# A change to a kernel

A Trainium2 kernel in raw Bass for eight cores. Each change is traced through the code before it is run; then its result is given, and at the end why.

## The inputs

From the reference program:

~~~python
kernel_name = 'mk_sandwich_d1_jaxref_1024_ee0b01'
def setup_inputs(seed: int = 0):
    np.random.seed(seed)
    _w = jnp.asarray
    def _L0_attn_setup():
        import jax, jax.numpy as jnp
        import numpy as np
        DIM = 1024
        def _circ_conv(x, key):
            D = x.shape[-1]
            return jnp.fft.irfft(jnp.fft.rfft(x, axis=-1) * jnp.fft.rfft(key), n=D, axis=-1)
        def _circ_corr(x, key):
            D = x.shape[-1]
            return jnp.fft.irfft(jnp.fft.rfft(x, axis=-1) * jnp.conj(jnp.fft.rfft(key)), n=D, axis=-1)
        key = jax.random.key(seed)
        k0, k1, k2 = jax.random.split(key, 3)
        B, T, D = (4, 2048, DIM)
        x = jax.random.normal(k0, (B, T, D), dtype=jnp.float32)
        bind_key = jax.random.normal(k1, (D,), dtype=jnp.float32) * 0.02
        unbind_key = jax.random.normal(k2, (D,), dtype=jnp.float32) * 0.02
        gate = jnp.ones((1,), dtype=jnp.float32)
        decay = jnp.asarray(0.9, dtype=jnp.float32)
        return {'x': x, 'bind_key': bind_key, 'unbind_key': unbind_key, 'gate': gate, 'decay': decay}
    _L0_attn_in = _L0_attn_setup()
    def _L0_ffn_setup():
        import jax, jax.numpy as jnp
        import numpy as np
        DIM = 1024
        HIDDEN = 3072
        SCALE = 1.0 / 127.0
        def _dequant(w_int, dtype):
            return w_int.astype(dtype) * jnp.asarray(SCALE, dtype)
        key = jax.random.key(seed)
        k_x, k_g, k_u, k_d = jax.random.split(key, 4)
        x = jax.random.normal(k_x, (4, 2048, DIM), dtype=jnp.float32)
        w_gate = jax.random.randint(k_g, (HIDDEN, DIM), -127, 128, dtype=jnp.int32)
        w_up = jax.random.randint(k_u, (HIDDEN, DIM), -127, 128, dtype=jnp.int32)
        w_down = jax.random.randint(k_d, (DIM, HIDDEN), -127, 128, dtype=jnp.int32)
        return {'x': x, 'w_gate': w_gate, 'w_up': w_up, 'w_down': w_down}
    _L0_ffn_in = _L0_ffn_setup()
    _d = {
        "L0_attn_x": _L0_attn_in["x"],
        "L0_attn_bind_key": _L0_attn_in["bind_key"],
        "L0_attn_unbind_key": _L0_attn_in["unbind_key"],
        "L0_attn_gate": _L0_attn_in["gate"],
        "L0_attn_decay": _L0_attn_in["decay"],
        "L0_ffn_w_gate": _L0_ffn_in["w_gate"],
        "L0_ffn_w_up": _L0_ffn_in["w_up"],
        "L0_ffn_w_down": _L0_ffn_in["w_down"],
    }
    _x0 = _d["L0_attn_x"]
    _d["L0_attn_x"] = jax.random.normal(jax.random.fold_in(jax.random.key(seed), 1), (8, 2048, 1024), dtype=_x0.dtype)
    del _x0
    return _d
~~~

## The kernel

This version passes the check below. Lines that stand in the diff are not repeated here, as marked.

~~~python
import numpy as np
from contextlib import ExitStack
import concourse.bass as bass
import concourse.mybir as mybir
from concourse.bass_utils import run_bass_kernel_spmd
F32 = mybir.dt.float32
F16 = mybir.dt.float16
BF16 = mybir.dt.bfloat16
I32 = mybir.dt.int32
AF = mybir.ActivationFunctionType
ALU = mybir.AluOpType
TN = 16
ND = 8
NH = 24
NSLOT = 3
EPS = 1e-5
INV_D = 1.0 / 1024.0
INV127 = 1.0 / 127.0
class Prog:
    def __init__(self, nc, es):
        self.nc, self.es = nc, es
        self.q = {k: [] for k in ("tensor", "vector", "scalar", "gpsimd", "sync")}
        self.sem, self.val, self.seen = {}, {}, {}
        for k in ("tensor", "vector", "scalar", "gpsimd"):
            self.new_sem(k)
    def new_sem(self, name):
        self.sem[name] = self.es.enter_context(self.nc.semaphore("s_" + name))
        self.val[name] = 0
    def wait(self, eng, *toks):
        for tok in toks:
            if tok is None:
                continue
            if isinstance(tok, list):
                self.wait(eng, *tok)
                continue
            name, v = tok
            if self.seen.get((eng, name), 0) >= v:
                continue
            self.seen[(eng, name)] = v
            self.q[eng].append(lambda e, s=self.sem[name], v=v: e.wait_ge(s, v))
    def put(self, eng, fn, *toks, sig=True):
        self.wait(eng, *toks)
        if not sig:
            self.q[eng].append(fn)
            return None
        self.val[eng] += 1
        self.q[eng].append(lambda e, f=fn, s=self.sem[eng]: f(e).then_inc(s, 1))
        return (eng, self.val[eng])
    def dma(self, eng, out, in_, name, *toks):
        if name not in self.sem:
            self.new_sem(name)
        self.wait(eng, *toks)
        self.val[name] += 16
        self.q[eng].append(lambda e, o=out, i=in_, s=self.sem[name]: e.dma_start(out=o, in_=i).then_inc(s, 16))
        return (name, self.val[name])
# ... lines 56 to 64 stand in the diff
    wdt = nc.dram_tensor("wdt", [128, NH * 1024], I32, kind="ExternalInput")
    out = nc.dram_tensor("out", [TN, 128, 1024], F32, kind="ExternalOutput")
    es = ExitStack()
    P = Prog(nc, es)
    top = [16512]
    def at(name, cols, dt, nbytes, off=None):
        if off is None:
            off = top[0]
            top[0] += (nbytes + 31) // 32 * 32
        return nc.alloc_sbuf_tensor_at(name, [128, cols], dt, offset=off), off
    X = [at(f"x{t}", 1024, F32, 4096)[0] for t in range(TN)]
    X2T, _ = at("x2t", 8192, BF16, 16384)
    H, HOFF = [], []
    for e in range(NH):
        h, o = at(f"h{e}", 1024, BF16, 2048)
        H.append(h)
        HOFF.append(o)
    WD, _ = at("wd", NH * 1024, BF16, NH * 2048)
    WGU, WOFF = [], []
    for i in range(NSLOT):
        wt, o = at(f"wgu{i}", 2048, BF16, 4096)
        WGU.append(wt)
        WOFF.append(o)
    V = [at(f"v{i}", 1024, F32, 4096)[0] for i in range(2)]
    X2S, _ = at("x2s", 1024, BF16, 2048)
    SIL = [at(f"sil{i}", 512, BF16, 1024)[0] for i in range(2)]
    G, _ = at("g", 1408, BF16, 2816)
    PW, _ = at("pw", 512, F32, 2048)
    L, _ = at("l", 512, F16, 1024)
    IDN, _ = at("idn", 128, BF16, 256)
    STA, _ = at("sta", 12 * 8, F32, 48 * 8)
# ... lines 96 to 111 stand in the diff
    X2S1, _ = at("x2s1", 1024, BF16, 2048, HOFF[4])
    ps = lambda n, cols, dt: es.enter_context(nc.psum_tensor(n, [128, cols], dt))
# ... lines 114 to 148 stand in the diff
    sq = [None] * TN
    lna = [None] * TN
    x1 = [None] * TN
    c2 = [None] * TN
    sqx = [None] * TN
    ln2 = [None] * TN
# ... lines 155 to 202 stand in the diff
            off = (512 * fc - 128 * a) % 1024
# ... lines 204 to 210 stand in the diff
            retr[t], ln1[t], x1[t - 2] if t >= 2 else None)
# ... lines 212 to 240 stand in the diff
            lna[t], sq[t])
# ... lines 242 to 254 stand in the diff
        old = (x2t[t - 2] if t >= 2 else None) if t < 8 else (x2t[t - 1] if t > 8 else sqx[15])
        x2[t] = P.put("scalar", lambda e: e.activation(
            x2_buf(t)[:], X[t][:], AF.Identity, bias=NB3[:, t:t + 1], scale=R3[:, t:t + 1]), ln2[t], old)
    def x2t_mm(t):
        for d in range(ND):
            x2t[t] = P.put("tensor", lambda e, d=d: e.transpose(
                PT[:, 128 * d:128 * d + 128], x2_buf(t)[:, 128 * d:128 * d + 128], IDN[:]),
                x2[t], ld_idn, free["pt"], sig=(d == ND - 1))
    def evt_op(t, eng, *toks):
        dst = X2T[:].rearrange("p (d t) -> p d t", d=ND)[:, :, 128 * (t % 8):128 * (t % 8) + 128]
        src = PT[:].rearrange("p (d t) -> p d t", d=ND)
        if eng == "scalar":
            evt[t] = P.put("scalar", lambda e: e.activation(dst, src, AF.Identity, bias=0.0, scale=1.0), x2t[t], *toks)
        else:
            evt[t] = P.put("vector", lambda e: e.tensor_copy(dst, src), x2t[t], *toks)
        free["pt"] = evt[t]
    wload = [None] * NH
# ... lines 272 to 279 stand in the diff
    SR = [(PA, 0, "pa0"), (PA, 1, "pa1"), (PS, 0, "ps")]
    def sbank(i):
# ... lines 282 to 359 stand in the diff
                yield e, c
# ... lines 361 to 416 stand in the diff
    def down(hf, tl):
        t = 8 * hf + tl
        pair, keys = dnp[tl % 3]
        c = tl // 4
        ends = []
        for fc in range(2):
            for e in range(NH):
                tok = P.put("tensor", lambda e_, fc=fc, e=e: e_.matmul(
                    pair[:, 512 * fc:512 * fc + 512], H[e][:, 128 * tl:128 * tl + 128],
                    WD[:, 1024 * e + 512 * fc:1024 * e + 512 * fc + 512], start=(e == 0), stop=(e == NH - 1)),
                    ht[(hf, e, c)], wd_tok[e // 4], [free[k] for k in keys], sig=(e == NH - 1))
            ends.append(tok)
            if hf == 0 and fc == 0:
                x2t_mm(8 + tl)
                evt_op(8 + tl, "scalar", dn_start)
        dn_end[(hf, tl)] = ends[1]
        P.put("vector", lambda e: e.bn_stats(STA[:, 12 * (t % 8):12 * (t % 8) + 6], pair[:, 0:512]), ends[0], sig=False)
# ... lines 434 to 462 stand in the diff
        down(1, tl)
    P.wait("sync", store)
    with nc.Block() as block:
        @block.sync
        def _(e):
            for f in P.q["sync"]:
                f(e)
        @block.gpsimd
        def _(e):
            for f in P.q["gpsimd"]:
                f(e)
        @block.vector
        def _(e):
            for f in P.q["vector"]:
                f(e)
        @block.scalar
        def _(e):
            for f in P.q["scalar"]:
                f(e)
        @block.tensor
        def _(e):
            for f in P.q["tensor"]:
                f(e)
    es.close()
    return nc
def kernel(L0_attn_x, L0_attn_bind_key, L0_attn_unbind_key, L0_attn_gate, L0_attn_decay,
           L0_ffn_w_gate, L0_ffn_w_up, L0_ffn_w_down):
    x = np.ascontiguousarray(np.asarray(L0_attn_x), dtype=np.float32)
    b = np.asarray(L0_attn_bind_key)
    u = np.asarray(L0_attn_unbind_key)
    gate = np.asarray(L0_attn_gate).reshape(1)
    decay = np.asarray(L0_attn_decay).reshape(())
    wg = np.asarray(L0_ffn_w_gate)
# ... lines 496 to 506 stand in the diff
    wgt = wg.reshape(NH, 128, ND, 128).transpose(0, 3, 2, 1).reshape(NH, 128, 1024)
    wut = wu.reshape(NH, 128, ND, 128).transpose(0, 3, 2, 1).reshape(NH, 128, 1024)
    wgu_h = np.ascontiguousarray(np.concatenate([wgt, wut], axis=2))
    wdt = np.ascontiguousarray(wd.T.reshape(NH, 128, 1024).transpose(1, 0, 2).reshape(128, NH * 1024))
    nc = build_nc()
# ... lines 512 to 518 stand in the diff
    return np.stack([res.results[c]["out"].reshape(2048, 1024) for c in range(8)], axis=0)
~~~

## The check

Each version is built for the chip and then run in the instruction-level simulator with its race detector on. The run must end, and the outputs must be finite and agree with the reference within bounds. A version can fail by a data race, a semaphore race, a deadlock, NaN or inf, wrong values, a read of memory that it has not written, or a refusal by the build. The simulator fills memory that was never written with NaN and refuses most reads of bytes that still belong to an earlier tile.

## Change 1, to the kernel above

~~~diff
--- before.py
+++ after.py
@@ -56,9 +56,9 @@
 def build_nc():
     nc = bass.Bass("TRN2", target_bir_lowering=False)
     xin = nc.dram_tensor("xin", [TN, 128, 1024], F32, kind="ExternalInput")
-    hbi = nc.dram_tensor("hbi", [128, 1920], F32, kind="ExternalInput")
-    hui = nc.dram_tensor("hui", [128, 1024], F32, kind="ExternalInput")
-    csti = nc.dram_tensor("csti", [128, 1536], F16, kind="ExternalInput")
+    hki = nc.dram_tensor("hki", [128, 789], F32, kind="ExternalInput")
+    csti = nc.dram_tensor("csti", [128, 640], F16, kind="ExternalInput")
+    cspi = nc.dram_tensor("cspi", [128, 512], F16, kind="ExternalInput")
     idni = nc.dram_tensor("idni", [128, 128], BF16, kind="ExternalInput")
     scai = nc.dram_tensor("scai", [128, 2], F32, kind="ExternalInput")
     wgu = nc.dram_tensor("wgu", [NH, 128, 2048], I32, kind="ExternalInput")
@@ -96,16 +96,17 @@
     MV, _ = at("mv", 2 * TN, F32, 8 * TN)
     col = lambda n, w=TN: at(n, w, F32, 4 * w)[0]
     SCA, SIG, LND, S8 = col("sca", 2), col("sig", 1), col("lnd", 1), col("s8", 8)
-    NHF, Z = col("nhf", 1), col("z", 1)
-    R1, NMX, NB1 = col("r1"), col("nmx"), col("nb1")
-    SV, SQV, R2, C2 = col("sv"), col("sqv"), col("r2"), col("c2")
+    Z, NHF = col("z", 1), col("nhf", 1)
+    R1, NB1, NB1S, NMXS = col("r1"), col("nb1"), col("nb1s"), col("nmxs")
+    SV, SQV, R2, NC2 = col("sv"), col("sqv"), col("r2"), col("nc2")
     SX, SQX, R3, NB3 = col("sx"), col("sqx"), col("r3"), col("nb3")
-    TA, TB, TC = col("ta"), col("tb"), col("tc")
+    MA, TA, MB, TB, GF = col("ma"), col("ta"), col("mb"), col("tb"), col("gf")
     assert top[0] <= 229368, top[0]
     LF, _ = at("lf", 512, F32, 2048, HOFF[0])
-    CST, _ = at("cst", 1536, F16, 3072, HOFF[1])
-    HB, _ = at("hb", 1920, BF16, 3840, WOFF[1])
-    HU, _ = at("hu", 1024, BF16, 2048, WOFF[2])
+    CST, _ = at("cst", 640, F16, 1280, HOFF[1])
+    CSP, _ = at("csp", 512, F16, 1024, HOFF[2])
+    HK, _ = at("hk", 789, BF16, 1578, HOFF[3])
+    WARM, _ = at("warm", 512, BF16, 1024, HOFF[5])
     XH = [[at(f"xh{c}_{i}", 1024, F16, 2048, HOFF[b + i])[0] for i in range(4)] for c, b in enumerate((20, 12, 20, 20))]
     ZT = [at(f"zt{c}", 4096, BF16, 8192, HOFF[b])[0] for c, b in enumerate((16, 8, 16, 16))]
     JNK = [at(f"jnk{i}", 1024, BF16, 2048, HOFF[6 + i])[0] for i in range(2)]
@@ -114,35 +115,44 @@
     PA, PB, PC = ps("pa", 1024, F32), ps("pb", 1024, F32), ps("pc", 1024, F32)
     PS = ps("psc", 512, F32)
     PT = ps("pt", 1024, BF16)
+    ld_hk = P.dma("gpsimd", HK[:], hki[:, :], "hk")
+    ld_sca = P.dma("scalar", SCA[:], scai[:, :], "sca")
     ld_cst = P.dma("scalar", CST[:], csti[:, :], "cst")
-    ld_sca = P.dma("scalar", SCA[:], scai[:, :], "sca")
     ld_idn = P.dma("scalar", IDN[:], idni[:, :], "idn")
-    ld_hu = P.dma("gpsimd", HU[:], hui[:, :], "hu")
-    ld_hb = P.dma("gpsimd", HB[:], hbi[:, :], "hb")
-    ld_x = [P.dma("sync", X[t][:], xin[t, :, :], f"x{t}") for t in range(TN)]
+    ld_csp = P.dma("scalar", CSP[:], cspi[:, :], "csp")
+    ld_x = []
+    for t in range(TN):
+        ld_x.append(P.dma("sync", X[t][:], xin[t, :, :], f"x{t}", ld_x[t - 3] if t >= 3 else None))
+    ms_w = P.put("vector", lambda e: e.memset(WARM[:], 0.0))
     ms_nh = P.put("gpsimd", lambda e: e.memset(NHF[:], -0.5))
     ms_z = P.put("vector", lambda e: e.memset(Z[:], 0.0))
+    free = {n: None for n in ("pa0", "pa1", "pb0", "pb1", "pc", "ps", "pt")}
+    def warm(n):
+        for i in range(n):
+            free["pb0"] = P.put("tensor", lambda e: e.matmul(
+                PB[:, 0:512], WARM[:, 0:128], WARM[:], start=True, stop=True), ms_w, sig=(i == n - 1))
     t = P.put("scalar", lambda e: e.activation(SIG[:], SCA[:, 0:1], AF.Sigmoid, bias=Z[:], scale=1.0), ld_sca, ms_z)
     t = P.put("vector", lambda e: e.tensor_scalar(SIG[:], SIG[:], 1e-18, None, ALU.max), t)
     t = P.put("scalar", lambda e: e.activation(LND[:], SIG[:], AF.Ln, bias=Z[:], scale=1.0), t)
-    t = P.put("scalar", lambda e: e.activation(LF[:], CST[:, 0:512], AF.Exp, bias=Z[:], scale=LND[:]), t, ld_cst)
-    tk_pw = P.put("scalar", lambda e: e.activation(PW[:], CST[:, 512:1024], AF.Exp, bias=Z[:], scale=LND[:]))
-    tk_l = P.put("vector", lambda e: e.tensor_tensor(L[:], LF[:], CST[:, 1024:1536], ALU.mult), t)
-    t = None
+    tk_lf = P.put("scalar", lambda e: e.activation(LF[:], CST[:, 0:512], AF.Exp, bias=Z[:], scale=LND[:]), t, ld_cst)
+    warm(10)
     for fc in range(2):
         for a in range(ND):
-            t = P.put("tensor", lambda e, fc=fc, a=a: e.matmul(
-                PC[:, 512 * fc:512 * fc + 512], HU[:, 128 * a:128 * a + 128],
-                HB[:, 128 * a + 512 * fc:128 * a + 512 * fc + 512], start=(a == 0), stop=(a == ND - 1)),
-                ld_hu, ld_hb, sig=(a == ND - 1))
-    pe_g = t
+            pe_g = P.put("tensor", lambda e, fc=fc, a=a: e.matmul(
+                PC[:, 512 * fc:512 * fc + 512], HK[:, 135 * fc + a:135 * fc + a + 128],
+                HK[:, 270 + a:270 + a + 512], start=(a == 0), stop=(a == ND - 1)),
+                ld_hk, sig=(a == ND - 1))
+    warm(10)
     P.put("scalar", lambda e: e.activation(G[:, 0:1024], PC[:], AF.Identity, bias=0.0, scale=SCA[:, 1:2]), pe_g)
     tk_g = P.put("scalar", lambda e: e.activation(G[:, 1024:1408], PC[:, 0:384], AF.Identity, bias=0.0, scale=SCA[:, 1:2]))
+    free["pc"] = tk_g
     st = [None] * TN
     ln1 = [None] * TN
+    ln1s = [None] * TN
     xh = [None] * TN
     scan = [[None] * ND for _ in range(4)]
     zt = [[None] * ND for _ in range(4)]
+    zt0 = None
     s8 = [None] * 4
     retr = [None] * TN
     vv = [None] * TN
@@ -155,48 +165,74 @@
     x2 = [None] * TN
     x2t = [None] * TN
     evt = [None] * TN
-    free = {n: None for n in ("pa0", "pa1", "pb0", "pb1", "pc", "ps", "pt")}
-    free["pc"] = tk_g
     def ln_stats(t):
         P.put("vector", lambda e: e.bn_stats(STA[:, 12 * (t % 8):12 * (t % 8) + 6], X[t][:, 0:512]), ld_x[t], sig=False)
         a = P.put("vector", lambda e: e.bn_stats(STA[:, 12 * (t % 8) + 6:12 * (t % 8) + 12], X[t][:, 512:1024]))
         st[t] = P.put("vector", lambda e: e.bn_aggr(MV[:, 2 * t:2 * t + 2], STA[:, 12 * (t % 8):12 * (t % 8) + 12]), a)
-    def power(dst, src, *toks):
-        return P.put("gpsimd", lambda e: e.tensor_tensor(dst, src, NHF[:], ALU.pow), *toks)
     def ts(dst, src, s1, s2, op0, op1, *toks):
         return P.put("gpsimd", lambda e: e.tensor_scalar(dst, src, s1, s2, op0, op1), *toks)
+    def rpow(dst, src, s1, op0, *toks):
+        a = ts(dst, src, s1, 1.0, op0, ALU.mult, *toks)
+        return P.put("gpsimd", lambda e: e.tensor_tensor(dst, dst, NHF[:], ALU.pow), ms_nh, a)
     def ln1_small(t):
         c = slice(t, t + 1)
-        a = ts(TA[:, c], MV[:, 2 * t + 1:2 * t + 2], EPS, 1.0, ALU.add, ALU.mult, st[t])
-        b = ts(NMX[:, c], MV[:, 2 * t:2 * t + 1], -1.0, 1.0, ALU.mult, ALU.mult)
-        a = power(R1[:, c], TA[:, c], a, ms_nh)
-        ln1[t] = ts(NB1[:, c], NMX[:, c], R1[:, c], 1.0, ALU.mult, ALU.mult, a, b)
-    def xhat(t):
+        a = rpow(R1[:, c], MV[:, 2 * t + 1:2 * t + 2], EPS, ALU.add, st[t])
+        ln1[t] = ts(NB1[:, c], MV[:, 2 * t:2 * t + 1], R1[:, c], -1.0, ALU.mult, ALU.mult, a)
+    def ln1_shift(t):
+        c = slice(t, t + 1)
+        ts(NMXS[:, c], MV[:, 2 * t:2 * t + 1], -1.0 / 32, 1.0, ALU.mult, ALU.mult)
+        ln1s[t] = ts(NB1S[:, c], NB1[:, c], 1.0 / 32, 1.0, ALU.mult, ALU.mult, ln1[t])
+    def xhat(t, eng="gpsimd"):
         ch, i = t // 4, t % 4
         old = scan[0][ND - 1] if ch == 2 else (scan[2][ND - 1] if ch == 3 else None)
-        xh[t] = P.put("gpsimd", lambda e: e.tensor_scalar(
-            XH[ch][i][:], X[t][:], R1[:, t:t + 1], NB1[:, t:t + 1], ALU.mult, ALU.add), ln1[t], old)
+        if eng == "scalar":
+            xh[t] = P.put("scalar", lambda e: e.activation(
+                XH[ch][i][:], X[t][:], AF.Identity, bias=NB1[:, t:t + 1], scale=R1[:, t:t + 1]), ln1[t], old)
+        else:
+            xh[t] = P.put("gpsimd", lambda e: e.tensor_scalar(
+                XH[ch][i][:], X[t][:], R1[:, t:t + 1], NB1[:, t:t + 1], ALU.mult, ALU.add), ln1[t], old)
     def scan_mm(ch, d, bank, key):
         for sg in range(4):
             scan[ch][d] = P.put("tensor", lambda e, sg=sg: e.matmul(
                 bank[:, 128 * sg:512], XH[ch][sg][:, 128 * d:128 * d + 128], L[:, 0:512 - 128 * sg],
                 start=(sg == 0), stop=(sg == 3), skip_group_check=True),
                 tk_l, xh[4 * ch + sg], free[key], sig=(sg == 3))
-    def scan_ev(ch, d, bank, key, eng="vector"):
+    def scan_ev(ch, d, bank, key):
         dst = ZT[ch][:, 512 * d:512 * d + 512]
         old = retr[3] if ch == 2 else (retr[11] if ch == 3 else None)
-        if ch == 0 and eng == "scalar":
-            zt[ch][d] = P.put("scalar", lambda e: e.activation(dst, bank[:], AF.Identity, bias=0.0, scale=1.0), scan[ch][d])
-        elif ch == 0:
-            zt[ch][d] = P.put("vector", lambda e: e.tensor_copy(dst, bank[:]), scan[ch][d])
-        else:
-            zt[ch][d] = P.put("vector", lambda e: e.scalar_tensor_tensor(
-                dst, PW[:], S8[:, d:d + 1], bank[:], ALU.mult, ALU.add), scan[ch][d], tk_pw, s8[ch - 1], old)
+        zt[ch][d] = P.put("vector", lambda e: e.scalar_tensor_tensor(
+            dst, PW[:], S8[:, d:d + 1], bank[:], ALU.mult, ALU.add), scan[ch][d], tk_pw, s8[ch - 1], old)
         free[key] = zt[ch][d]
         if d == ND - 1 and ch < 3:
-            s8[ch] = P.put("vector", lambda e: e.tensor_copy(
-                S8[:].rearrange("p (d o) -> p d o", o=1),
-                ZT[ch][:].rearrange("p (d t) -> p d t", d=ND)[:, :, 511:512]), zt[ch])
+            s8_op(ch, zt[ch])
+    def s8_op(ch, toks):
+        s8[ch] = P.put("vector", lambda e: e.tensor_copy(
+            S8[:].rearrange("p (d o) -> p d o", o=1),
+            ZT[ch][:].rearrange("p (d t) -> p d t", d=ND)[:, :, 511:512]), toks)
+    def scan_first():
+        for d in range(ND):
+            tok = P.put("tensor", lambda e, d=d: e.matmul(
+                PA[:, 128 * d:128 * d + 128], XH[0][0][:, 128 * d:128 * d + 128], L[:, 0:128],
+                start=True, stop=True), tk_l, xh[0], sig=(d == ND - 1))
+        z = P.put("scalar", lambda e: e.activation(
+            ZT[0][:].rearrange("p (d t) -> p d t", d=ND)[:, :, 0:128], PA[:].rearrange("p (d t) -> p d t", d=ND),
+            AF.Identity, bias=0.0, scale=1.0), tok)
+        free["pa0"] = free["pa1"] = z
+        return z
+    def scan_next(d, bank, key, eng):
+        for sg in range(4):
+            lo, off = (0, 128) if sg == 0 else (128 * sg - 128, 0)
+            tok = P.put("tensor", lambda e, sg=sg, lo=lo, off=off: e.matmul(
+                bank[:, lo:384], XH[0][sg][:, 128 * d:128 * d + 128], L[:, off:off + 384 - lo],
+                start=(sg == 0), stop=(sg == 3), skip_group_check=True),
+                tk_l, xh[sg], free[key], sig=(sg == 3))
+        scan[0][d] = tok
+        dst = ZT[0][:, 512 * d + 128:512 * d + 512]
+        if eng == "scalar":
+            zt[0][d] = P.put("scalar", lambda e: e.activation(dst, bank[:, 0:384], AF.Identity, bias=0.0, scale=1.0), tok)
+        else:
+            zt[0][d] = P.put("vector", lambda e: e.tensor_copy(dst, bank[:, 0:384]), tok)
+        free[key] = zt[0][d]
     def retr_mm(t, fc, pair, keys):
         ch, i = t // 4, t % 4
         for a in range(ND):
@@ -204,7 +240,7 @@
             retr[t] = P.put("tensor", lambda e, a=a, off=off: e.matmul(
                 pair[:, 512 * fc:512 * fc + 512], ZT[ch][:, 512 * a + 128 * i:512 * a + 128 * i + 128],
                 G[:, off:off + 512], start=(a == 0), stop=(a == ND - 1)),
-                zt[ch][a], tk_g, [free[k] for k in keys], sig=(a == ND - 1))
+                zt0 if t == 0 else zt[ch][a], tk_g, [free[k] for k in keys], sig=(a == ND - 1))
     def v_op(t, pair, keys):
         vv[t] = P.put("vector", lambda e: e.scalar_tensor_tensor(
             V[t % 2][:], X[t][:], R1[:, t:t + 1], pair[:], ALU.mult, ALU.add, accum_out=SV[:, t:t + 1]),
@@ -212,29 +248,21 @@
         for k in keys:
             free[k] = vv[t]
     jtok = [None, None, None]
+    jseq = []
     def junk(t):
         i = len(jseq) % 2 if t < 8 else 2
         jseq.append(i)
         return i, (JNK[i] if i < 2 else X2S)
-    jseq = []
     def sq_op(t):
         i, jnk = junk(t)
         jtok[i] = sq[t] = P.put("scalar", lambda e: e.activation(
-            jnk[:], V[t % 2][:], AF.Square, bias=NB1[:, t:t + 1], scale=1.0, accum_out=SQV[:, t:t + 1]),
-            vv[t], x2t[6] if t >= 8 else None, jtok[i])
-    def rstd_small(t, s, s2, shift, rdst, *toks):
+            jnk[:], V[t % 2][:], AF.Square, bias=NB1S[:, t:t + 1], scale=1.0 / 32, accum_out=SQV[:, t:t + 1]),
+            vv[t], ln1s[t], x2t[6] if t >= 8 else None, jtok[i])
+    def lna_small(t):
         c = slice(t, t + 1)
-        a = ts(TA[:, c], s[:, c], INV_D, shift[:, c], ALU.mult, ALU.add, *toks)
-        b = ts(TB[:, c], TA[:, c], TA[:, c], -1.0, ALU.mult, ALU.mult, a)
-        b = ts(TC[:, c], s2[:, c], INV_D, TB[:, c], ALU.mult, ALU.add, b)
-        b = ts(TC[:, c], TC[:, c], EPS, 1.0, ALU.add, ALU.mult, b)
-        return power(rdst[:, c], TC[:, c], b), a
-    def lna_small(t):
-        lna[t], _ = rstd_small(t, SV, SQV, NB1, R2, sq[t], vv[t])
-    def c2_small(t):
-        c = slice(t, t + 1)
-        a = ts(TB[:, c], SV[:, c], -INV_D, 1.0, ALU.mult, ALU.mult, lna[t])
-        c2[t] = ts(C2[:, c], TB[:, c], R2[:, c], 1.0, ALU.mult, ALU.mult, a)
+        a = ts(MA[:, c], SV[:, c], INV_D, NB1[:, c], ALU.mult, ALU.add, vv[t])
+        a = ts(TA[:, c], MA[:, c], MA[:, c], EPS, ALU.mult, ALU.subtract, a)
+        lna[t] = rpow(R2[:, c], SQV[:, c], TA[:, c], ALU.subtract, a, sq[t])
     def x1_op(t):
         x1[t] = P.put("vector", lambda e: e.scalar_tensor_tensor(
             X[t][:], V[t % 2][:], R2[:, t:t + 1], X[t][:], ALU.mult, ALU.add, accum_out=SX[:, t:t + 1]),
@@ -242,13 +270,14 @@
     def sqx_op(t):
         i, jnk = junk(t)
         jtok[i] = sqx[t] = P.put("scalar", lambda e: e.activation(
-            jnk[:], X[t][:], AF.Square, bias=NMX[:, t:t + 1], scale=1.0, accum_out=SQX[:, t:t + 1]), x1[t], jtok[i])
+            jnk[:], X[t][:], AF.Square, bias=NMXS[:, t:t + 1], scale=1.0 / 32, accum_out=SQX[:, t:t + 1]), x1[t], jtok[i])
     def ln2_small(t):
         c = slice(t, t + 1)
-        r, _ = rstd_small(t, SX, SQX, NMX, R3, sqx[t], c2[t])
-        r = ts(R3[:, c], R3[:, c], INV127, 1.0, ALU.mult, ALU.mult, r)
-        a = ts(TB[:, c], SX[:, c], -INV_D, 1.0, ALU.mult, ALU.mult)
-        ln2[t] = ts(NB3[:, c], TB[:, c], R3[:, c], 1.0, ALU.mult, ALU.mult, r, a)
+        c2[t] = ts(NC2[:, c], SV[:, c], INV_D, R2[:, c], ALU.mult, ALU.mult, lna[t])
+        a = ts(MB[:, c], SX[:, c], INV_D, MV[:, 2 * t:2 * t + 1], ALU.mult, ALU.subtract, x1[t])
+        a = ts(TB[:, c], MB[:, c], MB[:, c], EPS, ALU.mult, ALU.subtract, a)
+        a = rpow(R3[:, c], SQX[:, c], TB[:, c], ALU.subtract, a, sqx[t])
+        ln2[t] = ts(NB3[:, c], SX[:, c], -INV_D, R3[:, c], ALU.mult, ALU.mult, a)
     def x2_buf(t):
         return X2S1 if (t < 8 and t % 2 == 1) else X2S
     def x2_op(t):
@@ -272,8 +301,7 @@
     upend = {}
     def load_w(hf, e):
         i = (hf * NH + e) % NSLOT
-        old = upend.get(hf * NH + e - NSLOT, pe_g)
-        wload[e] = P.dma("gpsimd", WGU[i][:], wgu[e, :, :], f"wg{i}", old)
+        wload[e] = P.dma("gpsimd", WGU[i][:], wgu[e, :, :], f"wg{i}", upend.get(hf * NH + e - NSLOT))
     wd_tok = []
     def load_wd(i):
         wd_tok.append(P.dma("gpsimd", WD[:, 4096 * i:4096 * i + 4096], wdt[:, 4096 * i:4096 * i + 4096], f"wd{i}"))
@@ -282,78 +310,99 @@
         ten, h, key = SR[i % 3]
         return ten[:, 512 * h:512 * h + 512], key
     RP = [(PC, ["pc"]), (PB, ["pb0", "pb1"])]
+    ln_stats(0)
+    ln1_small(0)
+    xhat(0)
+    ln_stats(1)
+    tk_l = P.put("vector", lambda e: e.tensor_tensor(L[:, 0:128], LF[:, 0:128], CST[:, 512:640], ALU.mult), tk_lf)
+    tk_l = P.put("vector", lambda e: e.tensor_copy(L[:, 128:512], LF[:, 128:512]))
+    ln1_small(1)
+    xhat(1, "scalar")
+    scan_first_done = scan_first()
+    zt0 = scan_first_done
+    ln_stats(2)
+    ln1_small(2)
+    xhat(2)
+    ln_stats(3)
+    ln1_small(3)
+    xhat(3, "scalar")
+    tk_pw = P.put("scalar", lambda e: e.activation(PW[:], CSP[:], AF.Exp, bias=Z[:], scale=LND[:]), ld_csp)
+    for fc in range(2):
+        retr_mm(0, fc, *RP[0])
     for t in range(4):
+        ln1_shift(t)
+    ln_stats(4)
+    ln1_small(4)
+    xhat(4)
+    ln_stats(5)
+    ln1_small(5)
+    xhat(5)
+    v_op(0, *RP[0])
+    for d in range(ND):
+        b, key = sbank(d)
+        scan_next(d, b, key, "vector" if d % 2 else "scalar")
+        if d == 2:
+            sq_op(0)
+            lna_small(0)
+    s8_op(0, zt[0])
+    x1_op(0)
+    ln1_shift(4)
+    ln1_shift(5)
+    sqx_op(0)
+    ln2_small(0)
+    for t in (6, 7):
         ln_stats(t)
         ln1_small(t)
         xhat(t)
-    for d in range(ND):
-        b, k = sbank(d)
-        scan_mm(0, d, b, k)
-        scan_ev(0, d, b, k, "scalar" if d % 2 == 0 else "vector")
-    for t in (4, 5):
-        ln_stats(t)
-        ln1_small(t)
-        xhat(t)
-    def step(k):
-        if 1 <= k:
-            sqx_op(k - 1)
-            ln2_small(k - 1)
+        ln1_shift(t)
+    for k in range(1, 8):
+        for fc in range(2):
+            retr_mm(k, fc, *RP[k % 2])
+        if k >= 2:
+            x2t_mm(k - 2)
         v_op(k, *RP[k % 2])
         sq_op(k)
         lna_small(k)
-        if k >= 1:
-            x2_op(k - 1)
-    for k in range(8):
-        for fc in range(2):
-            retr_mm(k, fc, *RP[k % 2])
-        step(k)
+        x2_op(k - 1)
         if k >= 2:
-            x2t_mm(k - 2)
-            evt_op(k - 2, "scalar")
-        if k < 2:
-            ln_stats(6 + k)
-            ln1_small(6 + k)
-            xhat(6 + k)
-        x1_op(k)
-        c2_small(k)
-        if k == 2:
-            for d in range(ND):
-                b, key = sbank(ND + d)
+            evt_op(k - 2, "vector")
+        if k in (2, 3):
+            for d in range(4 * k - 8, 4 * k - 4):
+                b, key = sbank(d)
                 scan_mm(1, d, b, key)
                 scan_ev(1, d, b, key)
+        x1_op(k)
+        sqx_op(k)
+        ln2_small(k)
         if k == 3:
             for e in range(NSLOT):
                 load_w(0, e)
         if k >= 4:
             ln_stats(4 + k)
             ln1_small(4 + k)
+            ln1_shift(4 + k)
             xhat(4 + k)
     silt = [None, None]
     ht = {}
-    def slot(hf, n, e, c):
+    dn_end = {}
+    def products(hf, n, e, c, half):
         s = (hf * NH + e) % NSLOT
         ten, k0, k1 = ((PA, "pa0", "pa1"), (PB, "pb0", "pb1"))[(n + hf) % 2]
         ev = [evt[8 * hf + 4 * c + i] for i in range(4)]
-        for half, key in ((0, k0), (1, k1)):
-            for d in range(ND):
-                tok = P.put("tensor", lambda e_, d=d, half=half: e_.matmul(
-                    ten[:, 512 * half:512 * half + 512], WGU[s][:, 1024 * half + 128 * d:1024 * half + 128 * d + 128],
-                    X2T[:, 1024 * d + 512 * c:1024 * d + 512 * c + 512], start=(d == 0), stop=(d == ND - 1)),
-                    wload[e], ev, free[key], sig=(d == ND - 1))
-            if half == 0:
-                tg = tok
-        tu = tok
-        upend[hf * NH + e] = tu
-        sil = SIL[n % 2]
-        tsil = P.put("scalar", lambda e_: e_.activation(sil[:], ten[:, 0:512], AF.Silu, bias=Z[:], scale=1.0), tg, silt[n % 2])
-        free[k0] = tsil
-        th = P.put("vector", lambda e_: e_.scalar_tensor_tensor(
-            H[e][:, 512 * c:512 * c + 512], sil[:], INV127, ten[:, 512:1024], ALU.mult, ALU.mult),
-            tsil, tu, dn_end.get((hf - 1, 4 * c + 3)))
-        silt[n % 2] = th
-        free[k1] = th
-        ht[(hf, e, c)] = th
-    dn_end = {}
+        for d in range(ND):
+            tok = P.put("tensor", lambda e_, d=d: e_.matmul(
+                ten[:, 512 * half:512 * half + 512], WGU[s][:, 1024 * half + 128 * d:1024 * half + 128 * d + 128],
+                X2T[:, 1024 * d + 512 * c:1024 * d + 512 * c + 512], start=(d == 0), stop=(d == ND - 1)),
+                wload[e], ev, free[(k0, k1)[half]], sig=(d == ND - 1))
+        if half == 0:
+            silt[n % 2] = P.put("scalar", lambda e_: e_.activation(
+                SIL[n % 2][:], ten[:, 0:512], AF.Silu, bias=Z[:], scale=INV127), tok, silt[n % 2])
+            free[k0] = silt[n % 2]
+        else:
+            upend[hf * NH + e] = tok
+            ht[(hf, e, c)] = silt[n % 2] = free[k1] = P.put("vector", lambda e_: e_.scalar_tensor_tensor(
+                H[e][:, 512 * c:512 * c + 512], SIL[n % 2][:], INV127 * INV127, ten[:, 512:1024], ALU.mult, ALU.mult),
+                silt[n % 2], tok, dn_end.get((hf - 1, 4 * c + 3)))
     def order():
         for c in range(2):
             for e in range(NSLOT):
@@ -361,56 +410,47 @@
         for e in range(NSLOT, NH):
             for c in range(2):
                 yield e, c
-    items = {}
-    n = 3
+    work = {}
+    def put_at(n, half, fn):
+        work.setdefault((n, half), []).append(fn)
+    SB = [(PC[:, 0:512], "pc"), (PC[:, 512:1024], "pc1"), (PS[:], "ps")]
+    free["pc1"] = free["pc"]
+    def scan_item(ch, d):
+        b, key = SB[d % 3]
+        scan_mm(ch, d, b, key)
+        scan_ev(ch, d, b, key)
+    def retr_item(t, fc):
+        retr_mm(t, fc, PC, ["pc", "pc1"])
+        if fc == 1:
+            v_op(t, PC, ["pc", "pc1"])
+            sq_op(t)
+            lna_small(t)
+    put_at(0, 1, lambda: (x2t_mm(6), evt_op(6, "vector")))
+    put_at(2, 0, lambda: (x2t_mm(7), evt_op(7, "vector")))
+    n = 4
     for ch in (2, 3):
-        for d in range(0, ND, 2):
-            items[n] = [("s", ch, d), ("s", ch, d + 1)]
-            n += 1
+        for d in range(ND):
+            put_at(n + d // 2, d % 2, lambda ch=ch, d=d: scan_item(ch, d))
+        n += 4
         for t in range(4 * ch, 4 * ch + 4):
-            items[n] = [("r", t, 0)]
-            items[n + 1] = [("r", t, 1)]
+            put_at(n, 1, lambda t=t: retr_item(t, 0))
+            put_at(n + 1, 1, lambda t=t: retr_item(t, 1))
+            put_at(n + 2, 1, lambda t=t: x1_op(t))
+            put_at(n + 3, 0, lambda t=t: (sqx_op(t), ln2_small(t)))
             n += 2
-    later = {}
-    def at_slot(m, fn):
-        later.setdefault(m, []).append(fn)
     for t in range(12, 16):
-        m = 4 + 2 * (t - 12)
-        at_slot(m, lambda t=t: ln_stats(t))
-        at_slot(m, lambda t=t: ln1_small(t))
-        at_slot(max(m, 9), lambda t=t: xhat(t))
-    sqx_op(7)
-    ln2_small(7)
+        put_at(9 + 2 * (t - 12), 0, lambda t=t: (ln_stats(t), ln1_small(t), ln1_shift(t), xhat(t)))
     x2_op(7)
     for n, (e, c) in enumerate(order()):
-        slot(0, n, e, c)
-        if c == 1 and e + NSLOT < NH:
-            load_w(0, e + NSLOT)
-        if e in (3, 6, 9, 12, 15, 18) and c == 1:
-            load_wd(len(wd_tok))
-        for fn in later.pop(n, []):
-            fn()
-        if n == 0:
-            x2t_mm(6)
-            evt_op(6, "scalar")
-        if n == 2:
-            x2t_mm(7)
-            evt_op(7, "scalar")
-        for it in items.get(n, []):
-            if it[0] == "s":
-                _, ch, d = it
-                scan_mm(ch, d, PS[:], "ps")
-                scan_ev(ch, d, PS[:], "ps")
-            else:
-                _, t, fc = it
-                retr_mm(t, fc, PC, ["pc"])
-                if fc == 1:
-                    v_op(t, PC, ["pc"])
-                    sq_op(t)
-                    lna_small(t)
-                    at_slot(n + 1, lambda t=t: (x1_op(t), c2_small(t)))
-                    at_slot(n + 2, lambda t=t: (sqx_op(t), ln2_small(t)))
-    dnp = [(PC, ["pc"]), (PA, ["pa0", "pa1"]), (PB, ["pb0", "pb1"])]
+        for half in range(2):
+            products(0, n, e, c, half)
+            if half == 1 and c == 1 and e + NSLOT < NH:
+                load_w(0, e + NSLOT)
+            if half == 1 and e in (3, 6, 9, 12, 15, 18) and c == 1:
+                load_wd(len(wd_tok))
+            for fn in work.pop((n, half), []):
+                fn()
+    dnp = [(PC, ["pc", "pc1"]), (PA, ["pa0", "pa1"]), (PB, ["pb0", "pb1"])]
     fin = [None] * TN
     obuf = [None, None]
     store = []
@@ -434,29 +474,29 @@
         a = P.put("vector", lambda e: e.bn_stats(STA[:, 12 * (t % 8) + 6:12 * (t % 8) + 12], pair[:, 512:1024]), ends[1])
         a = P.put("vector", lambda e: e.bn_aggr(MV[:, 2 * t:2 * t + 2], STA[:, 12 * (t % 8):12 * (t % 8) + 12]), a)
         s = slice(t, t + 1)
-        b = ts(TA[:, s], MV[:, 2 * t + 1:2 * t + 2], EPS, 1.0, ALU.add, ALU.mult, a)
-        b = power(R1[:, s], TA[:, s], b)
-        g = ts(TB[:, s], MV[:, 2 * t:2 * t + 1], R1[:, s], -1.0, ALU.mult, ALU.mult, b)
-        g = ts(NB1[:, s], TB[:, s], C2[:, s], 1.0, ALU.add, ALU.mult, g, c2[t])
+        b = rpow(R1[:, s], MV[:, 2 * t + 1:2 * t + 2], EPS, ALU.add, a)
+        g = ts(GF[:, s], MV[:, 2 * t:2 * t + 1], R1[:, s], NC2[:, s], ALU.mult, ALU.add, b, c2[t])
         o = V[tl % 2]
-        y = P.put("scalar", lambda e: e.activation(o[:], pair[:], AF.Identity, bias=NB1[:, s], scale=R1[:, s]), g, obuf[tl % 2])
+        for lo, hi in (((0, 512), (512, 1024)) if t == TN - 1 else ((0, 1024),)):
+            y = P.put("scalar", lambda e, lo=lo, hi=hi: e.activation(
+                o[:, lo:hi], pair[:, lo:hi], AF.Identity, bias=0.0, scale=R1[:, s]), b, obuf[tl % 2])
+            fin[t] = P.put("vector", lambda e, lo=lo, hi=hi: e.scalar_tensor_tensor(
+                X[t][:, lo:hi], o[:, lo:hi], GF[:, s], X[t][:, lo:hi], ALU.subtract, ALU.add), y, g)
+            store.append(P.dma("sync", out[t, :, lo:hi], X[t][:, lo:hi], f"st{t}_{lo}", fin[t]))
         for k in keys:
             free[k] = y
-        fin[t] = P.put("vector", lambda e: e.tensor_tensor(X[t][:], X[t][:], o[:], ALU.add), y)
         obuf[tl % 2] = fin[t]
-        store.append(P.dma("sync", out[t, :, :], X[t][:], f"st{t}", fin[t]))
     dn_start = upend[NH - 1]
     x2_op(8)
     for tl in range(8):
-        if tl < 7:
-            pass
         down(0, tl)
         if tl < 7:
             x2_op(9 + tl)
         if tl < NSLOT:
             load_w(1, tl)
     for n, (e, c) in enumerate(order()):
-        slot(1, n, e, c)
+        for half in range(2):
+            products(1, n, e, c, half)
         if c == 1 and e + NSLOT < NH:
             load_w(1, e + NSLOT)
     for tl in range(8):
@@ -496,11 +536,13 @@
     wu = np.asarray(L0_ffn_w_up)
     wd = np.asarray(L0_ffn_w_down)
     q = np.arange(128)[:, None]
-    hbi = np.ascontiguousarray(b[(q + np.arange(1920)[None, :]) % 1024])
-    hui = np.ascontiguousarray(u[(q + np.arange(1024)[None, :]) % 1024])
+    n = np.arange(135)[None, :]
+    hki = np.ascontiguousarray(np.concatenate(
+        [u[(8 * q + n) % 1024], u[(8 * q + n + 512) % 1024], b[(8 * q + np.arange(519)[None, :]) % 1024]], axis=1))
     jj = np.arange(512)[None, :]
     csti = np.ascontiguousarray(np.concatenate(
-        [np.maximum(jj - q, 0), np.broadcast_to(jj + 1, (128, 512)), jj >= q], axis=1).astype(np.float16))
+        [np.maximum(jj - q, 0), jj[:, :128] >= q], axis=1).astype(np.float16))
+    cspi = np.ascontiguousarray(np.broadcast_to(jj + 1, (128, 512)).astype(np.float16))
     idni = np.eye(128, dtype=np.float32).astype(mybir.dt.np(BF16))
     scai = np.ascontiguousarray(np.concatenate(
         [np.broadcast_to(decay, (128, 1)), np.broadcast_to(gate, (128, 1))], axis=1).astype(np.float32))
@@ -512,7 +554,7 @@
     in_maps = []
     for c in range(8):
         in_maps.append(dict(
-            xin=x[c].reshape(TN, 128, 1024), hbi=hbi, hui=hui, csti=csti, idni=idni, scai=scai,
+            xin=x[c].reshape(TN, 128, 1024), hki=hki, csti=csti, cspi=cspi, idni=idni, scai=scai,
             wgu=wgu_h, wdt=wdt,
         ))
     res = run_bass_kernel_spmd(nc, in_maps, core_ids=list(range(8)))
~~~

### Trace

1. The hunks in order.
- DRAM inputs: `hbi`/`hui` become `hki` [128,789]; `csti` shrinks to 640 columns; `cspi` is new.
- Columns: NB1S, NMXS, NC2, MA, MB, GF are new. Overlays: CSP on H[2], HK on H[3], WARM on H[5].
- Prologue: `warm` writes PB bank 0; the x loads are chained three apart; G comes from HK; L is built in two pieces.
- Statistics: `rpow`, `ln1_shift`, 1/32 scales, and `lna_small` and `ln2_small` rewritten.
- Scan: chunk 0 splits into `scan_first` and `scan_next`.
- `load_w` drops its `pe_g` wait.
- Main loops: new prologue order, `products` per half, the `work` table, and key `pc1` for PC's second bank.
- `down`: GF replaces the bias, and tile 15 is evacuated and stored in halves.
- Host: `hki`, `csti`, `cspi`.

2. Space. 16512 + X 65536 = 82048; X2T 98432; H 147584; WD 196736; WGU 209024; V 217216; X2S 219264; SIL 221312; G 224128; PW 226176; L 227200; IDN 227456; STA 227840; MV 227968. SCA, SIG, LND and S8 take 32 each: 228096. Z and NHF: 228160. Seventeen 64-byte columns: 229248. The assert allows 229368, so it fits.

3. G. The old sum is G[p,j] = Σ u[n+p]·b[n+j] with n = 128a+q. The new one uses n = 8q+a. For fc=1 it needs b[n+j+512], which is the same sum with u[n+p+512], and block two holds `u[(8q + n + 512) % 1024]`. Last trip fc=1, a=7: lhsT columns 142..269 and rhs columns 277..788, inside 789. The bf16 starts fall on odd elements; the Trainium skill's SBUF page requires only element-size alignment. The cast load is issued from gpsimd, which the skill's DMA page requires. `pe_g` is None on unsignalled trips but ends as the token of fc=1, a=7.

4. Is WARM written before it is read? `ms_w` is waited on by `warm`. The PB results are never read, and `retr_mm(1)` waits on `free["pb0"]`.

5. L. The mask matters only for j<128, since q≤127. `L[:, 128:512]` is copied without a wait, but vector has just waited on `tk_lf`. `tk_l` becomes the second vector token, whose count covers the first. Matmuls reading L wait on it.

6. `scan_first` writes PA in eight 128-column pieces, each start and stop, with nothing accumulated. One scalar read after the signalled d=7 fills columns 0..127 of every d block, and both PA keys are set to it. `scan_next`: sg=0 reads L[128:512] into 0:384; sg=1 L[0:384] into 0:384; sg=2 L[0:256] into 128:384; sg=3 L[0:128] into 256:384. This is the old sum with columns shifted by 128. Evacuation covers 512d+128..512d+511. `retr_mm(0)` waits on `zt0`; tiles 1 to 3 wait on `zt[0][a]`. `s8_op(0, zt[0])` waits on scalar and vector tokens together.

7. Does `xhat(1, "scalar")` read X before it is loaded? It waits on `ln1[1]`, whose gpsimd chain waited on `st[1]`, which waited on the load. XH[2] overwrites XH[0] only after `scan[0][7]`. That is a tensor count, and PE matmuls complete in program order per the skill's TensorE page, so `scan_first` is covered as well.

8. Arithmetic. SQV = Σ((V+NB1)/32)² = mean square; TA = mean² − EPS; R2 = (SQV−TA)^(−1/2). SQX and TB work alike around the original mean. X2 loses its 1/127, so gate takes `scale=INV127` and up takes `INV127 * INV127`, one of those factors serving w_down. In `down`, GF = mean·R1 + SV/D·R2, and the result is o − GF + X, where X lacks −SV/D·R2. These agree.

9. Who orders NMXS? `ln1_shift` issues it without keeping its token, then NB1S. `sq_op(t)` waits on `ln1s[t]`, a later gpsimd count, and precedes `sqx_op(t)` on scalar. GpSimd is strict FIFO per the skill, and per-partition column work stays on one core. MA's read of NB1 follows the earlier gpsimd wait on `ln1[t]` in `ln1_shift`. Shifts for 0..3 are emitted before `sq_op(0)`, 4..7 before the k loop, 8..11 at k=4..7 and 12..15 at slots 9..15, all before their `sq_op`.

10. MV[2t] is now read late, in `ln2_small`, and rewritten in `down`. That read precedes `ln2[t]`, which leads to x2, the transpose, the products and the `ends` that vector waits on. R1's rewrite follows the same chain. Ordered.

11. The k loop. k=1: retr into PB, v_op, x2_op(0) with `ln2[0]` already emitted. k=2: x2t_mm(0) and evt(0). scan(1) runs d=0..3 at k=2 and 4..7 at k=3, before retr 4 at k=4. k=7: evt(5). evt(6) comes at (0,1) and evt(7) at (2,0); c=1 products start at n=3. No `evt` is missing when read.

12. The slot table. Chunk 2 scans occupy n=4..7, tiles 8..11 n=8..15, chunk 3 scans 16..19, tiles 12..15 n=20..27, with the final sqx at 29 of 48. xhat(12) at (9,0) follows scan[2][7] at (7,1). Scan 3 at (16,0) follows retr[11] at (15,1). x1_op(t) precedes v_op(t+2). Does H overwrite live ZT? H[16] is first written at n=32, after retr 15 at n=27; H[20] comes at n=40, after scan 3. H[4] at n=8 follows x2t(7) at n=2. The vector write of each H waits on a later product of the in-order PE.

13. `pc1`. It starts equal to `free["pc"]`, which is `vv[6]`, and covers both banks. Scan items use each key separately; `retr_item` and `down` wait on both and release both. PA and PB halves use one key per bank: scalar frees half 0, vector half 1. SIL's writer waits on vector's token from n−2.

14. `load_w` without `pe_g`: HB and HU no longer lie in WGU, so the first three loads meet no earlier accessor; later ones wait on `upend`.

15. `down` at t=15: both y pieces wait on b and `obuf`, the fins on y and g, and the stores use two semaphores. Keys are freed with the second y, which also follows the vector stats through b. `y` for the next user of V waits on `fin`.

16. Can the queues lock? Every waited token is returned by an earlier emission, and each queue runs in emission order, so no cycle forms. The chained x loads refer three back.

17. The riskiest new access is the untracked NMXS read in `sqx_op`, closed by `ln1s[t]` in `sq_op`'s waits. No fault was found; the version should pass.

Verdict before the run: it passes the check (chance of passing: 88 in 100).

### Result

The version passed the check.

## Why change 1 passed

A near version failed with a semaphore race:

~~~text
SemaphoreRace: SP (I-231) waits for semaphore $149 s_st15 >= 16, which can be met by SP (I-213) (incremented it to 16) and also by SP (I-215) (incremented it to 32): on hardware the wait may pass after either.
~~~

From that version to this one:

~~~diff
--- before.py
+++ after.py
@@ -483,5 +483,5 @@
             fin[t] = P.put("vector", lambda e, lo=lo, hi=hi: e.scalar_tensor_tensor(
                 X[t][:, lo:hi], o[:, lo:hi], GF[:, s], X[t][:, lo:hi], ALU.subtract, ALU.add), y, g)
-            store.append(P.dma("sync", out[t, :, lo:hi], X[t][:, lo:hi], f"st{t}", fin[t]))
+            store.append(P.dma("sync", out[t, :, lo:hi], X[t][:, lo:hi], f"st{t}_{lo}", fin[t]))
         for k in keys:
             free[k] = y
~~~

The near version breaks at the split last store. For `t == TN - 1` the loop over `((0, 512), (512, 1024))` issues two stores from the sync queue, and the second waits for its own `fin[t]` but not for the first store's completion.

`dma` creates one semaphore per name and adds 16 for each use of that name. In the near version both halves use `f"st{t}"`, so `s_st15` gets two increments and `store` holds the tokens 16 and 32. `P.wait("sync", store)` then emits a wait for 16 followed by one for 32. The message names this case: the wait `>= 16` "can be met by SP (I-213)" and "also by SP (I-215)".

In this version `f"st{t}_{lo}"` gives `st15_0` and `st15_512`. Each has one DMA and one wait for 16, so only that store can satisfy its wait.

The deciding rule comes from the message. The Trainium skill's DMA page agrees: completion is not FIFO per issuing engine, and with two DMAs in flight on one semaphore a lower threshold can pass on the later one's early increments. In the near version the following wait for 32 would still have covered both stores; whether a chip run would suffer there is not run.

The trace in hindsight. The forecast was right. Step 15 holds the deciding point, "the stores use two semaphores", in one clause: it neither quotes `f"st{t}_{lo}"` nor says what a shared name would do, and step 17 ranks the NMXS read as riskiest instead. The near version's failure answers that pick: the fault it shows is the store name.

Step 8 holds at "GF = mean·R1 + SV/D·R2, and the result is o − GF + X, where X lacks −SV/D·R2". That value of GF is right and the sum agrees.

Recounted, the space total in step 2 is 229248 against 229368.

Step 16 rests on a general statement about emission order, which the passing run bears out for this program in the simulator.

To carry over. When a change splits one DMA into several that may be in flight together, check that each piece has its own semaphore name, or that no wait uses an intermediate count of a shared one.
